# A change to a kernel

A Trainium2 kernel in raw Bass. Each change is traced through the code before it is run; then its result is given, and at the end why.

## The inputs

From the reference program:

~~~python
kernel_name = 'mk_sandwich_d2_jaxref_r8_966fe1'
~~~

The reference program's inputs, by name, type and shape:

~~~text
L0_attn_hidden_states: float32 [2, 512, 512]
L0_attn_W_in: float32 [2048, 512]
L0_attn_conv_w: float32 [1024, 4]
L0_attn_conv_b: float32 [1024]
L0_attn_W_x: float32 [64, 1024]
L0_attn_W_dt: float32 [1024, 32]
L0_attn_b_dt: float32 [1024]
L0_attn_A_log: float32 [1024, 16]
L0_attn_D: float32 [1024]
L0_attn_W_out: float32 [512, 1024]
L0_ffn_gate_qweight: int32 [64, 1376]
L0_ffn_gate_scales: float16 [4, 1376]
L0_ffn_gate_zeros: int32 [4, 172]
L0_ffn_up_qweight: int32 [64, 1376]
L0_ffn_up_scales: float16 [4, 1376]
L0_ffn_up_zeros: int32 [4, 172]
L0_ffn_down_qweight: int32 [172, 512]
L0_ffn_down_scales: float16 [11, 512]
L0_ffn_down_zeros: int32 [11, 64]
L1_attn_Wq: float32 [512, 16, 32]
L1_attn_bq: float32 [16, 32]
L1_attn_Wk: float32 [512, 16, 1]
L1_attn_bk: float32 [16, 1]
L1_attn_Wv: float32 [512, 16, 1]
L1_attn_bv: float32 [16, 1]
L1_ffn_gate_w: float32 [512, 8]
L1_ffn_up_w: float32 [512, 1024]
L1_ffn_down_w: float32 [1024, 512]
L1_ffn_fc1_w: float32 [512, 256]
L1_ffn_fc2_w: float32 [256, 512]
L1_ffn_expert_w: float32 [256, 256]
L1_ffn_ln_gamma: float32 [512]
L1_ffn_ln_beta: float32 [512]
~~~

## The kernel

This version passes the check below. Parts that the changes do not touch are left out, as marked.

~~~python
import numpy as np
import concourse.bass as bass
from concourse import mybir
from contextlib import ExitStack
F32 = mybir.dt.float32
F16 = mybir.dt.float16
F32R = mybir.dt.float32r
I32 = mybir.dt.int32
ALU = mybir.AluOpType
ACT = mybir.ActivationFunctionType
AX = mybir.AxisListType
P = 128
NB = 2
L = 512
NT = L // P
H = 512
KH = H // P
DIN = 1024
DC = DIN // P
NS = 16
R = 32
KCONV = 4
INTER = 1376
IC = -(-INTER // P)
IPAD = IC * P
DH = 16
NH = 32
# ... lines 28 to 30 left out
NE = 8
HCS = 4
DBS = 3
SG = 4
GN = NS // SG
QP = GN * KH // 2
NCH = NB * DC
NPAIR = NCH * QP
BIG = 1e30
TINY = 1e-20
# ... lines 41 to 44 left out
POOL_C = (1, 4, 6)
def on_pool(i):
    return i % QP in POOL_C
def dve_c(i):
# ... lines 49 to 61 stand in the diff
    if cc + 2 < NCH and s == (1 if cc == DT_LATE else 0):
        items += [("dt", cc + 2)]
    return items + SIDE.get((cc, s), [])
def pair_of(item):
    for cc in range(NCH):
        for s in range(GN):
            if item in side_work(cc, s):
                return cc * QP + 2 * s
# ... lines 70 to 76 stand in the diff
    items += [("tr", "ffn", 0, t) for t in range(NT)]
    items += [("out", 1, t) for t in range(NT)]
    for i in range(IC):
        items += [("g", 0, i), ("u", 0, i)]
        if i == IC - 1:
            items += [("tr", "ffn", 1, t) for t in range(NT)]
# ... lines 83 to 90 left out
    for b in range(NB):
# ... lines 92 to 94 left out
        for i in range(MI):
            items += [("up", b, i)]
            if b == 0 and i == 1:
                items += [("tr", "att", 1, t) for t in range(NT)]
            if b == 0 and i == 2:
                items += [("qkv", 1)]
            if b == 0 and i == MI - 1:
# ... lines 102 to 112 stand in the diff
          down_in, fc1_in, fc2_in, exp_in, gamma_in, beta_in, out):
    WORK = pe_order()
    LN = ln_order()
    NG = len(LN)
    XN = {}
    for item in WORK:
# ... lines 119 to 124 left out
    with ExitStack() as ctx:
        def sem(name):
            return ctx.enter_context(nc.semaphore(name))
# ... lines 128 to 130 left out
        def at(name, kb, shape, dt=F32):
            return nc.alloc_sbuf_tensor_at(name, [P, *shape], dt, offset=base + int(kb * KB))
        x = at("x", 0, [NB * NT, H])
        ident = at("ident", 16, [P])
        meanmat = at("meanmat", 16.5, [64])
        shift = at("shift", 16.75, [1], I32)
        epst = at("epst", 16.78125, [2])
        bst = at("bst", 16.8125, [NT, 6])
        mv = at("mv", 17, [NG, NT, 2])
        std = at("std", 18, [NG, NT])
        rstd = at("rstd", 18.5, [NG, NT])
# ... lines 142 to 147 left out
        mask = at("mask", 26.875, [SG])
        wx = at("wx", 20, [DC, 64])
        wdt = at("wdt", 22, [DIN])
        par = at("par", 26, [3, DC])
        convw = at("convw", 26.125, [DC, KCONV])
        aneg = at("aneg", 26.25, [KH, DC, GN])
        w_x = at("w_x", 27, [KH, DIN])
        w_g = at("w_g", 43, [KH, DIN])
# ... lines 156 to 158 left out
        rep_dt = at("rep_dt", 91, [2, KH, L])
        rep_du = at("rep_du", 107, [2, KH, L])
        u0 = at("u0", 123, [DC, L])
        u1 = at("u1", 139, [DC, L])
        u = [u0, u1]
        g = at("g", 155, [DC, L])
        gated = [g, u0]
        dbu = at("dbu", 171, [DBS, 2, L])
# ... lines 167 to 172 stand in the diff
        sq = at("sq", 201, [L])
        rr = at("rr", 201, [L])
        ssmn = at("ssmn", 203, [L])
        dt_t = at("dt_t", 205, [L])
        obuf = [at("obuf0", 195, [NT, H]), at("obuf1", 141, [NT, H])]
        zr = at("zr", 59, [IPAD // 8], I32)
        zi = at("zi", 60, [IPAD], I32)
        zs = at("zs", 66, [IPAD], F16)
        zo = at("zo", 69, [IPAD])
        zdr = at("zdr", 75, [H // 8], I32)
        zdi = at("zdi", 76, [H], I32)
        zds = at("zds", 78, [H], F16)
        zdo = at("zdo", 79, [H])
        shifts = at("shifts", 81, [8], I32)
# ... lines 187 to 236 left out
        lat_hi = at("lat_hi", 195, [LAT, L], F32R)
        lat_lo = at("lat_lo", 199, [LAT, L], F32R)
        eo_hi = at("eo_hi", 97, [LAT, L], F32R)
        eo_lo = at("eo_lo", 101, [LAT, L], F32R)
# ... lines 241 to 250 stand in the diff
        ld_b = [[sem(f"ld_b{b}_{n}") for n in range(GN)] for b in range(NB)]
        ld_c = [[sem(f"ld_c{b}_{n}") for n in range(GN)] for b in range(NB)]
        ld_rdt = [sem(f"ld_rdt{n}") for n in range(2)]
        ld_rdu = [sem(f"ld_rdu{n}") for n in range(2)]
        rep_stored = sem("rep_stored")
# ... lines 256 to 262 left out
        a_ready = sem("a_ready")
        work_ready = sem("work_ready")
# ... lines 265 to 269 left out
        conv_ready = sem("conv_ready")
        u_ready = sem("u_ready")
        sq_ready = sem("sq_ready")
        sq_taken = sem("sq_taken")
# ... lines 274 to 280 stand in the diff
        gate_copied = [sem(f"gate_copied{b}") for b in range(NB)]
        eps_ready = sem("eps_ready")
        exp_done = sem("exp_done")
        bmul_done = sem("bmul_done")
# ... lines 285 to 326 left out
        def bank(item):
            return psum[:, RING + ring(item)[0], :]
        def taken_sem(item):
            return taken[ring(item)[0]]
        def wait_work(eng, item):
            eng.wait_ge(work_ready, WORK[item] + 1)
        def wait_taken(eng, item):
            eng.wait_ge(taken_sem(item), ring(item)[1] + 1)
# ... lines 335 to 339 left out
        @block.sync
        def _(sp_):
            def load(dst, src, s):
                sp_.dma_start(dst, src).then_inc(s, 16)
# ... lines 344 to 372 stand in the diff
            sp_.wait_ge(z_stored, 32)
            def store_bc(b):
                sp_.wait_ge(ssmn_ready, b + 1)
                sp_.dma_start(bc_dram[b], ssmn[R:R + 2 * NS, :]).then_inc(bc_stored, 16)
                sp_.wait_ge(bc_stored, 16 * (b + 1))
            def load_b(b, n):
                if b:
                    sp_.wait_ge(bmul_done, (DC - 1) * QP + 2 * n + 2)
                load(bc[:, n, :], bc_dram[b:b + 1, SG * n:SG * (n + 1), :].broadcast_to([P // SG, SG, L]), ld_b[b][n])
            def load_c(b, n):
                if b:
                    wait_c(sp_, (DC - 1) * QP + 2 * n + 1)
# ... lines 385 to 395 stand in the diff
                for k in range(KH):
                    load(rep_dt[:, cc % 2, k, :], spread(rep_dram[0, cc], k), ld_rdt[cc % 2])
                if cc >= 2:
                    sp_.wait_ge(bmul_done, (cc - 1) * QP)
# ... lines 400 to 410 stand in the diff
                store_rep(cc)
                load_rep(cc)
                if cc == DC - 2:
                    wait_taken(sp_, ("x", 1, DC - 1))
# ... lines 415 to 441 left out
            wait_taken(sp_, ("out", 0, NT - 1))
# ... lines 443 to 488 left out
        def _(pe):
            def start(item):
                used = ring(item)[1]
                if used:
                    pe.wait_ge(taken_sem(item), used)
            def turn(layer, b, t, src):
# ... lines 495 to 498 left out
                for k in range(KH):
                    last = pe.transpose(bank(item)[:, k * P:(k + 1) * P], src[:, n, k * P:(k + 1) * P], ident[:])
                last.then_inc(work_ready, 1)
            def product(item, parts, rows=P, cols=slice(0, L)):
                for n, (lhsT, rhs) in enumerate(parts):
                    last = pe.matmul(bank(item)[0:rows, cols], lhsT, rhs, start=(n == 0), stop=(n == len(parts) - 1))
# ... lines 505 to 512 left out
            def ssm_first(c):
                pe.wait_ge(u_ready, c + 1)
                last = pe.matmul(psum[0:2 * R, 0, :], wx[:, c, :], u0[:, c, :], start=(c == 0), stop=(c == DC - 1))
                if c == DC - 1:
                    last.then_inc(ssm_ready, 1)
            def ssm_second():
# ... lines 519 to 521 left out
                product(item, [(wx[:, c, :], u1[:, c, :]) for c in range(DC)], rows=2 * R).then_inc(work_ready, 1)
            def ms_part(b):
                item = ("ms", b)
                start(item)
                pe.wait_ge(sq_ready, b + 1)
                product(item, [(meanmat[0:2 * R, :], sq[0:2 * R, :])], rows=2 * R).then_inc(work_ready, 1)
            def dt_part(cc):
# ... lines 529 to 532 left out
                product(item, [(wdt[0:2 * R + 1, c * P:(c + 1) * P], ssmn[0:2 * R + 1, :])]).then_inc(work_ready, 1)
            def gate_part(b, c):
                item = ("gate", b, c)
                start(item)
                product(item, [(w_g[:, k, c * P:(c + 1) * P], xT[:, k, :]) for k in range(KH)])\
                    .then_inc(work_ready, 1)
            def out_part(b, t):
                item = ("out", b, t)
                start(item)
                product(item, [(gated[b][:, c, t * P:(t + 1) * P], wout[:, c, :]) for c in range(DC)])\
                    .then_inc(work_ready, 1)
            def qkv_part(b):
                pe.wait_ge(ld_att, 16 * 7)
                pe.wait_ge(wq_done, 2)
                for t in range(NT):
                    wait_taken(pe, ("tr", "att", b, t))
                start(("qkv", b))
                for t in range(NT):
# ... lines 551 to 578 stand in the diff
            for cc in range(NCH):
                b, c = divmod(cc, DC)
                for s in range(GN):
                    for item in side_work(cc, s):
# ... lines 583 to 586 left out
                        if item[0] == "x":
                            if item[2] == 0:
                                for t in range(NT):
                                    wait_taken(pe, ("tr", "ssm", 1, t))
# ... lines 591 to 601 left out
                    if s == 0:
# ... lines 603 to 605 left out
                        for k in range(KH):
                            last = pe.matmul(y_rows(k), diag[:, k * P // KH:(k + 1) * P // KH], u[b][:, c, :],
                                             start=True, stop=False)
                        last.then_inc(diag_used, 1)
                    i = cc * QP + 2 * s
                    if cc == 0 and s == 0:
                        pe.wait_ge(stk_ready, 1)
                    wait_c(pe, i + 1)
                    for k in range(KH):
                        last = pe.matmul(y_rows(k), stk[:], hc[:, (i + k // 2) % HCS, k % 2, :], start=False,
# ... lines 616 to 622 left out
            for b in range(NB):
                for t in range(NT):
                    wait_taken(pe, ("tr", "ffn", b, t))
                def down(i):
# ... lines 627 to 633 left out
                    for t in range(NT):
                        cols = slice(t * P, (t + 1) * P)
                        for n, (v, w) in enumerate(halves(it_hi[:, k % 2, cols], it_lo[:, k % 2, cols],
                                                          d_hi[:, i, :], d_lo[:, i, :])):
                            last = pe.matmul(psum[:, t, :], v, w, start=(i == 0 and n == 0),
# ... lines 639 to 674 left out
            for b in range(NB):
# ... lines 676 to 718 left out
                def moe_down(i):
# ... lines 720 to 727 left out
                    for t in range(NT):
                        tok = slice(t * P, (t + 1) * P)
                        for n, (v, w) in enumerate(halves(h2_hi[:, k % 2, tok], h2_lo[:, k % 2, tok],
                                                          moe_w["down"][1][:, i, :], moe_w["down"][2][:, i, :])):
                            last = pe.matmul(psum[:, t, :], v, w, start=(i == 0 and n == 0),
# ... lines 733 to 757 left out
        def _(dve):
            n_chain = [0]
            def link(ins):
                n_chain[0] += 1
                ins.then_inc(dve_chain, 1)
                dve.wait_ge(dve_chain, n_chain[0])
            def stats(group, tiles):
                n = LN[group]
                for j, tile in enumerate(tiles):
                    last = dve.bn_stats(bst[:, j, :], tile)
                link(last)
                for j in range(len(tiles)):
                    last = dve.bn_aggr(mv[:, n, j, :], bst[:, j, :])
                last.then_inc(stats_ready, 1)
                dve.wait_ge(stats_ready, n + 1)
            def inv_std(group, tiles):
                n = LN[group]
                dve.wait_ge(std_ready, n + 1)
# ... lines 776 to 779 left out
            def x_tiles(b):
                return [x[:, b * NT + t, :] for t in range(NT)]
# ... lines 782 to 788 left out
            def conv(b, c):
                item = ("x", b, c)
                dve.wait_ge(conv_ready, b * DC + c + 1)
                a, src = u[b][:, c, :], bank(item)
                for j in range(1, KCONV):
                    last = dve.scalar_tensor_tensor(a[:, j:], src[:, 0:L - j],
# ... lines 795 to 798 left out
                last.then_inc(taken_sem(item), 1)
# ... lines 800 to 812 left out
            def times_c(i):
# ... lines 814 to 816 left out
                if i % (DC * QP) < QP:
                    dve.wait_ge(ld_c[i // (DC * QP)][n], 16)
                free_hc(i)
                dve.tensor_tensor(hc[:, i % HCS], psum[:, two, :],
                                  bc[:, GN + n, :].unsqueeze(1).broadcast_to([P, 2, L]), ALU.mult)\
                    .then_inc(cmul_done, 1)
            def dt_sum(cc):
                item = ("dt", cc)
# ... lines 825 to 832 stand in the diff
                dve.wait_ge(gate_done, b * 2 + c // 4 + 1)
                dve.tensor_tensor(gated[b][:, c, :], gated[b][:, c, :], psum[:, Y_BANK, :], ALU.mult)\
                    .then_inc(y_taken, 1)
            def normed_ssm(b):
                dve.wait_ge(rr_ready, b + 1)
                dve.tensor_tensor(ssmn[0:64, :], ssm[0:64, :], rr[0:64, :], ALU.mult).then_inc(ssmn_ready, 1)
            def out_add(b):
                group = ("out", b)
                for t in range(NT):
                    link(dve.tensor_scalar(obuf[b][:, t, :], obuf[b][:, t, :], mean_of(group, t),
                                           rstd_of(group, t), ALU.subtract, ALU.mult))
                    dve.tensor_tensor(x[:, b * NT + t, :], x[:, b * NT + t, :], obuf[b][:, t, :], ALU.add)\
                        .then_inc(out_done, 1)
# ... lines 846 to 869 stand in the diff
                                       shifts[0:rows, :].unsqueeze(1).broadcast_to([rows, n, 8]),
                                       ALU.logical_shift_right))
# ... lines 872 to 889 stand in the diff
                if not on_pool(i):
# ... lines 891 to 902 stand in the diff
                    normed_ssm(1)
                if i == pair_of(("out", 0, NT - 1)) + 4:
                    for t in range(NT):
                        wait_taken(dve, ("out", 0, t))
                    stats(("out", 0), [obuf[0][:, t, :] for t in range(NT)])
# ... lines 908 to 911 left out
                    stats(("ffn", 0), x_tiles(0))
# ... lines 913 to 915 left out
            def unpack(i):
# ... lines 917 to 922 left out
                dve.tensor_tensor(w_gu[s][:], q_gu[s][:], s_gu[s][:], ALU.mult).then_inc(q_done, 1)
                dve.tensor_tensor(w_d[s][:], q_d[s][:], s_d[s][:], ALU.mult).then_inc(q_done, 1)
# ... lines 925 to 927 left out
            def low_turned(b):
                for t in range(NT):
# ... lines 930 to 932 left out
                    dve.tensor_tensor(xf_lo[b][:, :, cols], bank(item).rearrange("p (k t) -> p k t", k=KH),
                                      xf_hi[b][:, :, cols], ALU.subtract).then_inc(taken_sem(item), 1)
# ... lines 935 to 955 left out
            def ffn_stats16(b):
                dve.wait_ge(y16_done, NT * (b + 1))
                n = LN[("ffn16", b)]
                for t in range(NT):
                    last = dve.bn_stats(bst[:, t, :], y16[:, t, :])
                link(last)
                for t in range(NT):
                    last = dve.bn_aggr(mv[:, n, t, :], bst[:, t, :])
# ... lines 964 to 998 left out
            def att_add(b):
                group = ("atto", b)
                inv_std(group, NT)
                for t in range(NT):
                    last = dve.tensor_scalar(on[:, t, :], num[:, t, :], mean_of(group, t), rstd_of(group, t),
                                             ALU.subtract, ALU.mult)
                link(last)
                for t in range(NT):
                    x3 = x[:, b * NT + t, :].rearrange("p (d h) -> p d h", d=DH)
                    last = dve.tensor_tensor(x3, x3, on[:, t, :].unsqueeze(2).broadcast_to([P, DH, NH]), ALU.add)
# ... lines 1009 to 1036 left out
                norm_tile("ffn", 0, t, xnc)
# ... lines 1038 to 1052 left out
                    stats(("ffn", 1), x_tiles(1))
# ... lines 1054 to 1064 left out
                    norm_tile("ffn", 1, 0, xnc)
                    norm_tile("ffn", 1, 1, xnc)
            norm_tile("ffn", 1, 2, xnc)
            norm_tile("ffn", 1, 3, xnc)
# ... lines 1069 to 1169 left out
        def _(act):
            n_chain = [0]
            def link(ins):
                n_chain[0] += 1
                ins.then_inc(act_chain, 1)
                act.wait_ge(act_chain, n_chain[0])
            def root(group, tiles):
                n = LN[group]
                act.wait_ge(stats_ready, n + 1)
                link(act.activation(std[:, n, 0:tiles], mv[:, n, 0:tiles, 1], ACT.Ln, bias=epst[:, 0:1]))
                act.activation(rstd[:, n, 0:tiles], std[:, n, 0:tiles], ACT.Exp, scale=-0.5)\
                    .then_inc(std_ready, 1)
            def root16(b):
                act.wait_ge(stats_ready, LN[("ffn16", b)] + 1)
                act.activation(ve16[:, b, :, 1], ve16[:, b, :, 0], ACT.Sqrt).then_inc(std_ready, 1)
            def take_turned(layer, b, t, dst):
                item = ("tr", layer, b, t)
                wait_work(act, item)
                act.copy(dst[:, :, t * P:(t + 1) * P], bank(item).rearrange("p (k t) -> p k t", k=KH))\
                    .then_inc(taken_sem(item), 1)
            def keep_gate(b, c):
                item = ("gate", b, c)
                wait_work(act, item)
                act.copy(gated[b][:, c, :], bank(item)).then_inc(taken_sem(item), 1)
            def silu_gates(b, h):
                part = slice(4 * h, 4 * h + 4)
                for c in range(4 * h, 4 * h + 4):
                    wait_taken(act, ("gate", b, c))
                act.activation(gated[b][:, part, :], gated[b][:, part, :], ACT.Silu).then_inc(gate_done, 1)
            def silu_u(h):
                part = slice(4 * h, 4 * h + 4)
                for c in range(4 * h, 4 * h + 4):
                    wait_taken(act, ("x", 1, c))
                act.activation(u1[:, part, :], u1[:, part, :], ACT.Silu).then_inc(u_ready, 1)
            def conv_tap(b, c):
                item = ("x", b, c)
                wait_work(act, item)
                act.activation(u[b][:, c, :], bank(item), ACT.Identity, bias=par[:, 0, c:c + 1],
                               scale=convw[:, c, KCONV - 1:KCONV]).then_inc(conv_ready, 1)
            def conv_silu(c):
                wait_taken(act, ("x", 0, c))
                act.activation(u0[:, c, :], u0[:, c, :], ACT.Silu).then_inc(u_ready, 1)
# ... lines 1212 to 1226 stand in the diff
                act.activation(rr[0:64, :], bank(item)[0:64, :], ACT.Ln, bias=epst[0:64, 1:2])\
                    .then_inc(taken_sem(item), 1)
                wait_taken(act, item)
                act.activation(rr[0:64, :], rr[0:64, :], ACT.Exp, scale=-0.5).then_inc(rr_ready, 1)
# ... lines 1231 to 1238 stand in the diff
            def sp_log(cc):
                act.activation(dt_t[:], dt_t[:], ACT.Ln, bias=1.0).then_inc(sp_ready, 1)
            def d_matrix(cc):
                if cc:
# ... lines 1243 to 1248 left out
                        act.wait_ge(scan_done, i - 1)
                    else:
                        act.wait_ge(cmul_done, dve_c(i - 2))
            def decay(i):
# ... lines 1253 to 1260 stand in the diff
                                          scale=aneg[:, k, c, n:n + 1])
                last.then_inc(exp_done, 1)
            def take_out(b, t):
                item = ("out", b, t)
                wait_work(act, item)
# ... lines 1266 to 1300 stand in the diff
                    late = cc == DT_LATE
                    if q == 3 + late:
                        sp_abs(cc + 2)
                    if q == 4 + late:
                        sp_exp(cc + 2)
                    if q == 5 + late:
                        sp_log(cc + 2)
                for t in range(NT):
                    if i == pair_of(("tr", "ssm", 1, t)) + 3:
                        take_turned("ssm", 1, t, xT)
                    if i == pair_of(("out", 0, t)) + 4:
                        take_out(0, t)
                for c in range(DC):
                    if i == pair_of(("x", 1, c)) + 4:
# ... lines 1315 to 1327 stand in the diff
                if i == pair_of(("x", 1, 7)) + 6:
                    silu_u(1)
                if i == pair_of(("gate", 1, 3)) + 6:
# ... lines 1331 to 1337 stand in the diff
                    root(("out", 0), NT)
                if i == pair_of(("out", 0, NT - 1)) + 14:
                    root(("ffn", 0), NT)
            def high_weights(i):
                act.wait_ge(w_done, 2 * (i + 1))
                act.copy(gu_hi[:, i, :], w_gu[i % 3][:]).then_inc(whi_done, 1)
                act.copy(d_hi[:, i, :], w_d[i % 3][:]).then_inc(whi_done, 1)
# ... lines 1345 to 1356 left out
            def high_moe_weights(load_no, n, names):
                act.wait_ge(ld_moe[load_no], 16 * 3)
                for name in names:
                    w, w_hi, _ = moe_w[name]
                    act.copy(w_hi[:], w[:]).then_inc(mw_hi[n], 1)
            def high_moe_chunk(load_no, n, name, k):
                act.wait_ge(ld_moe[load_no], 16)
                w, w_hi, _ = moe_w[name]
                act.copy(w_hi[:, k], w[:, k]).then_inc(mw_hi[n], 1)
# ... lines 1366 to 1455 left out
            for b in range(NB):
# ... lines 1457 to 1467 left out
                for t in range(NT):
                    item = ("routed", b, t)
                    wait_work(act, item)
                    act.activation(rt[b][:, t, :], bank(item), ACT.Identity, scale=rw[:, b, t:t + 1])\
                        .then_inc(taken_sem(item), 1)
# ... lines 1473 to 1475 left out
                for i in range(MI):
# ... lines 1477 to 1492 left out
                    elif i == 1:
                        for t in range(NT):
                            root(("moeo", 0, t), 1)
            for name in ("moei", "moeo"):
                for t in range(NT):
                    root((name, 1, t), 1)
        @block.gpsimd
# ... lines 1500 to 1518 stand in the diff
                                   bc[:, n, :].unsqueeze(1).broadcast_to([P, 2, L]), ALU.mult).then_inc(bmul_done, 1)
            def times_c(i):
                n = i % QP // 2
                pool.wait_ge(scan_done, i + 1)
                if i % (DC * QP) < QP:
                    pool.wait_ge(ld_c[i // (DC * QP)][n], 16)
# ... lines 1525 to 1532 stand in the diff
                cc, q = divmod(i, QP)
                if on_pool(i):
# ... lines 1535 to 1540 stand in the diff
                s = i % 3
                pool.wait_ge(q_done, 2 * i + 2)
                pool.tensor_tensor(w_gu[s][:], w_gu[s][:], z_gu[s][:], ALU.subtract).then_inc(w_done, 1)
                pool.tensor_tensor(w_d[s][:], w_d[s][:], z_d[s][:], ALU.subtract).then_inc(w_done, 1)
# ... lines 1545 to 1551 left out
            def add_out(b, tiles):
                for t in tiles:
                    k = b * NT + t
                    pool.wait_ge(yn_done, k + 1)
                    pool.tensor_tensor(x[:, k, :], x[:, k, :], rt[b][:, t, :], ALU.add).then_inc(x_done, 1)
# ... lines 1557 to 1580 left out
def kernel(**inputs):
# ... lines 1582 to 1605 left out
    arrays = {
# ... lines 1607 to 1610 left out
        "shifts_in": np.tile(np.arange(8, dtype=np.int32) * 4, (P, 1)),
# ... lines 1612 to 1647 left out
~~~

## The check

Each version is built for the chip and then run in the instruction-level simulator with its race detector on. The run must end, and the outputs must be finite and agree with the reference within bounds. A version can fail by a data race, a semaphore race, a deadlock, NaN or inf, wrong values, a read of memory that it has not written, or a refusal by the build. The simulator fills memory that was never written with NaN and refuses most reads of bytes that still belong to an earlier tile.

## Change 1, to the kernel above

~~~diff
--- before.py
+++ after.py
@@ -49,13 +49,16 @@
     return sum(not on_pool(j) for j in range(i + 1))
 def pool_c(i):
     return sum(on_pool(j) for j in range(i + 1))
-SIDE = {(0, 1): [("tr", "ssm", 1, 0), ("tr", "ssm", 1, 1)], (0, 2): [("tr", "ssm", 1, 2), ("tr", "ssm", 1, 3)],
-        (0, 3): [("x", 1, 0)], (1, 1): [("x", 1, 1)], (1, 3): [("x", 1, 2)], (2, 1): [("x", 1, 3)],
-        (2, 3): [("x", 1, 4)], (3, 1): [("x", 1, 5)], (3, 3): [("x", 1, 6)], (4, 1): [("x", 1, 7)],
+SIDE = {(0, 1): [("gate", 0, 4)], (0, 2): [("gate", 0, 5)], (0, 3): [("gate", 0, 6)],
+        (1, 1): [("gate", 0, 7)], (1, 2): [("tr", "ssm", 1, 0), ("tr", "ssm", 1, 1)],
+        (1, 3): [("tr", "ssm", 1, 2), ("tr", "ssm", 1, 3)], (2, 1): [("x", 1, 0)],
+        (2, 2): [("x", 1, 1)], (2, 3): [("x", 1, 2)], (3, 1): [("x", 1, 3)], (3, 2): [("x", 1, 4)],
+        (3, 3): [("x", 1, 5)], (4, 0): [("x", 1, 6)], (4, 1): [("x", 1, 7)],
         (4, 3): [("gate", 1, 0)], (5, 1): [("ssm", 1)], (5, 2): [("gate", 1, 1)], (5, 3): [("ms", 1)],
         (6, 2): [("gate", 1, 2)], (6, 3): [("gate", 1, 3)], (7, 1): [("gate", 1, 4)], (7, 2): [("gate", 1, 5)],
         (7, 3): [("gate", 1, 6)], (8, 0): [("gate", 1, 7)], (8, 1): [("out", 0, 0)], (8, 3): [("out", 0, 1)],
         (9, 1): [("out", 0, 2)], (9, 3): [("out", 0, 3)]}
+GATES_FIRST = 4
 DT_LATE = DC - 2
 def side_work(cc, s):
     items = []
@@ -70,7 +73,8 @@
     return None
 def pe_order():
     items = [("tr", "ssm", 0, t) for t in range(NT)] + [("x", 0, c) for c in range(DC)]
-    items += [("ms", 0), ("gate", 0, 0), ("dt", 0), ("dt", 1)] + [("gate", 0, c) for c in range(1, DC)]
+    items += [("gate", 0, 0), ("ms", 0), ("dt", 0), ("dt", 1), ("gate", 0, 1)]
+    items += [("gate", 0, c) for c in range(2, GATES_FIRST)]
     for cc in range(NCH):
         for s in range(GN):
             items += side_work(cc, s)
@@ -102,11 +106,12 @@
                 items += [("tr", "moe", 1, t) for t in range(NT)]
     return {item: n for n, item in enumerate(items)}
 def ln_order():
-    groups = [("ssm", 0), ("ssm", 1), ("out", 0), ("ffn", 0), ("out", 1), ("ffn", 1)]
+    groups = [("ssm", 1), ("out", 0), ("ffn", 0), ("out", 1), ("ffn", 1)]
     for b in range(NB):
         groups += [("ffn16", b), ("att", b), ("atto", b), ("moe", b)]
     for b in range(NB):
         groups += [("moei", b, t) for t in range(NT)] + [("moeo", b, t) for t in range(NT)]
+    groups += [("ssm", 0)]
     return {g: n for n, g in enumerate(groups)}
 def build(nc, x_in, ident_in, meanmat_in, shift_in, shifts_in, w_in, conv_in, par_in, alog_in, wx_in, wdt_in,
           wout_in, qgu_in, qd_in, sgu_in, zgu_in, sd_in, zd_in, wq_in, wkv_in, bq_in, bkv_in, gate_in, up_in,
@@ -167,6 +172,8 @@
         al4 = at("al4", 171, [KH, DC, NS])
         am4 = at("am4", 173, [KH, DC, NS])
         du_t = at("du_t", 183, [L])
+        sel = at("sel", 185, [P // SG, SG])
+        sel1 = at("sel1", 185.5, [P // SG])
         xT = at("xT", 187, [KH, L])
         xn = at("xn", 195, [2, H])
         ssm = at("ssm", 199, [L])
@@ -241,10 +248,12 @@
         rt = [at("rt0", 35, [NT, H]), at("rt1", 171, [NT, H])]
         psum = ctx.enter_context(nc.psum_tensor("psum", [P, 8, L], F32))
         Y_BANK, RING = 4, 5
-        ld_x = [sem(f"ld_x{b}") for b in range(NB)]
+        ld_xt = [sem(f"ld_xt{t}") for t in range(NT)]
+        ld_x1 = sem("ld_x1")
+        ld_ident = sem("ld_ident")
         ld_const = sem("ld_const")
         ld_z = sem("ld_z")
-        ld_wx = [sem(f"ld_wx{k}") for k in range(KH)]
+        ld_wx = [sem(f"ld_wx{h}") for h in range(2)]
         ld_wg = sem("ld_wg")
         ld_ssmw = sem("ld_ssmw")
         ld_wout = sem("ld_wout")
@@ -274,7 +283,14 @@
         rr_ready = sem("rr_ready")
         ssmn_ready = sem("ssmn_ready")
         sp_ready = sem("sp_ready")
-        dt_ready = sem("dt_ready")
+        first_stats = sem("first_stats")
+        first_std = sem("first_std")
+        sel_ready = sem("sel_ready")
+        du0_ready = sem("du0_ready")
+        spread_done = sem("spread_done")
+        spread_dt = sem("spread_dt")
+        spread_du = sem("spread_du")
+        reset_done = sem("reset_done")
         dut_ready = sem("dut_ready")
         bias_ready = sem("bias_ready")
         stk_ready = sem("stk_ready")
@@ -344,29 +360,34 @@
             def spread(src, k):
                 return src[k * P // KH:(k + 1) * P // KH, :].rearrange("d n -> d () n")\
                     .broadcast_to([P // SG, SG, src.shape[1]])
-            load(x[:, 0:NT, :], x_in[0:L, :].rearrange("(t p) n -> p t n", p=P), ld_x[0])
-            load(ident[:], ident_in, ld_const)
+            for t in range(NT):
+                load(x[:, t, :], x_in[t * P:(t + 1) * P, :], ld_xt[t])
+                if t == 0:
+                    load(ident[:], ident_in, ld_ident)
+            def load_wx(h):
+                part = slice(h * DIN // 2, (h + 1) * DIN // 2)
+                load(w_x[:, :, part], w_in[:, part].rearrange("(k p) n -> p k n", p=P), ld_wx[h])
+            load_wx(0)
+            load(convw[:], conv_in.rearrange("p (c k) -> p c k", c=DC), ld_const)
+            load(par[:], par_in.rearrange("p (c k) -> p c k", c=3), ld_const)
+            load_wx(1)
+            load(wx[:], wx_in.rearrange("p (c k) -> p c k", c=DC), ld_ssmw)
             load(meanmat[0:64, :], meanmat_in, ld_const)
             load(shift[:], shift_in, ld_const)
-            load(convw[:], conv_in.rearrange("p (c k) -> p c k", c=DC), ld_const)
-            load(par[:], par_in.rearrange("p (c k) -> p c k", c=3), ld_const)
+            load(zr[0:2 * KH, :], zgu_in, ld_z)
+            load(zs[0:2 * KH, :], sgu_in, ld_z)
+            load(zdr[0:IC, :], zd_in, ld_z)
+            load(zds[0:IC, :], sd_in, ld_z)
+            load(shifts[:], shifts_in, ld_z)
             for k in range(KH):
                 load(al4[:, k].rearrange("p c n -> p (c n)"), spread(alog_in, k), ld_const)
-            for k in range(KH):
-                load(w_x[:, k, :], w_in[k * P:(k + 1) * P, 0:DIN], ld_wx[k])
-            load(wx[:], wx_in.rearrange("p (c k) -> p c k", c=DC), ld_ssmw)
+            load(w_g[:], w_in[:, DIN:2 * DIN].rearrange("(k p) n -> p k n", p=P), ld_wg)
             load(wdt[0:R, :], wdt_in, ld_ssmw)
             for c in range(DC):
                 sp_.dma_start(wdt[2 * R:2 * R + 1, c * P:(c + 1) * P],
                               par_in[:, DC + c:DC + c + 1].rearrange("p o -> o p"),
                               allow_slow_non_contiguous=True).then_inc(ld_ssmw, 16)
-            load(zr[0:2 * KH, :], zgu_in, ld_z)
-            load(zs[0:2 * KH, :], sgu_in, ld_z)
-            load(zdr[0:IC, :], zd_in, ld_z)
-            load(zds[0:IC, :], sd_in, ld_z)
-            load(shifts[:], shifts_in, ld_z)
-            load(x[:, NT:2 * NT, :], x_in[L:2 * L, :].rearrange("(t p) n -> p t n", p=P), ld_x[1])
-            load(w_g[:], w_in[:, DIN:2 * DIN].rearrange("(k p) n -> p k n", p=P), ld_wg)
+            load(x[:, NT:2 * NT, :], x_in[L:2 * L, :].rearrange("(t p) n -> p t n", p=P), ld_x1)
             sp_.wait_ge(z_done, 2)
             sp_.dma_start(zgu_dram, zo[0:2 * KH, :]).then_inc(z_stored, 16)
             sp_.dma_start(zd_dram, zdo[0:IC, :]).then_inc(z_stored, 16)
@@ -385,11 +406,11 @@
                 a = NS + SG * n
                 load(bc[:, GN + n, :], bc_dram[b:b + 1, a:a + SG, :].broadcast_to([P // SG, SG, L]), ld_c[b][n])
             def store_rep(cc):
-                sp_.wait_ge(dut_ready, 2 * cc + 1)
+                sp_.wait_ge(dut_ready, 2 * cc - 1)
                 sp_.dma_start(rep_dram[1, cc], du_t[:]).then_inc(rep_stored, 16)
-                sp_.wait_ge(dut_ready, 2 * cc + 2)
+                sp_.wait_ge(dut_ready, 2 * cc)
                 sp_.dma_start(rep_dram[0, cc], dt_t[:]).then_inc(rep_stored, 16)
-                sp_.wait_ge(rep_stored, 32 * (cc + 1))
+                sp_.wait_ge(rep_stored, 32 * cc)
             def load_rep(cc):
                 if cc >= 2:
                     sp_.wait_ge(exp_done, (cc - 1) * QP)
@@ -400,11 +421,7 @@
                 for k in range(KH):
                     load(rep_du[:, cc % 2, k, :], spread(rep_dram[1, cc], k), ld_rdu[cc % 2])
             store_bc(0)
-            load_b(0, 0)
-            load_c(0, 0)
-            store_rep(0)
-            load_rep(0)
-            for n in range(1, GN):
+            for n in range(GN):
                 load_b(0, n)
                 load_c(0, n)
             for cc in range(1, DC):
@@ -551,28 +568,52 @@
                     last = product(("qkv", b), [(xTa[b][:, k, t * P:(t + 1) * P], wqkv[:, k, :]) for k in range(KH)],
                                    cols=slice(t * QKV, (t + 1) * QKV))
                 last.then_inc(work_ready, 1)
-            pe.wait_ge(ld_const, 16 * 9)
+            pe.wait_ge(ld_ident, 16)
             for t in range(NT):
                 turn("ssm", 0, t, xn)
             for t in range(NT):
                 wait_taken(pe, ("tr", "ssm", 0, t))
-            for k in range(KH):
-                pe.wait_ge(ld_wx[k], 16)
+            def spread_chunk(src):
+                for k in range(KH):
+                    rows = slice(k * P // KH, (k + 1) * P // KH)
+                    last = pe.matmul(psum[:, k, :], sel[rows].rearrange("p d j -> p (d j)"), src[rows, :],
+                                     start=True, stop=True)
+                last.then_inc(spread_done, 1)
+            def gate_half(b, c, h):
+                item = ("gate", b, c)
+                if h == 0:
+                    start(item)
+                for k in range(2 * h, 2 * h + 2):
+                    last = pe.matmul(bank(item), w_g[:, k, c * P:(c + 1) * P], xT[:, k, :], start=(k == 0),
+                                     stop=(k == KH - 1))
+                if h == 1:
+                    last.then_inc(work_ready, 1)
             for c in range(DC):
+                if c % 4 == 0:
+                    pe.wait_ge(ld_wx[c // 4], 16)
                 x_part(0, c)
                 if c == 2:
                     pe.wait_ge(ld_ssmw, 16 * (2 + DC))
                 if c >= 2:
                     ssm_first(c - 2)
             ssm_first(DC - 2)
-            ssm_first(DC - 1)
-            ms_part(0)
             pe.wait_ge(ld_wg, 16)
             gate_part(0, 0)
+            ssm_first(DC - 1)
+            pe.wait_ge(ld_const, 16 * 8)
+            ms_part(0)
+            gate_half(0, 1, 0)
             pe.wait_ge(bias_ready, 2)
             dt_part(0)
             dt_part(1)
-            for c in range(1, DC):
+            gate_half(0, 1, 1)
+            pe.wait_ge(sel_ready, 1)
+            wait_taken(pe, ("dt", 0))
+            spread_chunk(dt_t)
+            pe.wait_ge(du0_ready, 1)
+            pe.wait_ge(spread_dt, 2)
+            spread_chunk(du_t)
+            for c in range(2, GATES_FIRST):
                 gate_part(0, c)
             def y_rows(k):
                 return psum[k * P // KH:(k + 1) * P // KH, Y_BANK, :]
@@ -825,8 +866,6 @@
                 dve.wait_ge(sp_ready, cc + 1)
                 dve.scalar_tensor_tensor(dt_t[:], bank(item), 0.0, dt_t[:], ALU.max, ALU.add)\
                     .then_inc(taken_sem(item), 1)
-                wait_taken(dve, item)
-                dve.nop().then_inc(dt_ready, 1)
             def take_y(cc):
                 b, c = divmod(cc, DC)
                 dve.wait_ge(nsum_done, GN * (cc + 1))
@@ -846,24 +885,30 @@
                 dve.wait_ge(out_done, NT * (b + 1))
             dve.memset(epst[:, 0:1], EPS).then_inc(eps_ready, 1)
             dve.memset(epst[:, 1:2], EPS_RMS).then_inc(eps_ready, 1)
-            dve.wait_ge(ld_x[0], 16)
-            stats(("ssm", 0), x_tiles(0))
-            inv_std(("ssm", 0), NT)
-            for t in range(NT):
+            def first_of(t):
+                dve.wait_ge(ld_xt[t], 16)
+                link(dve.bn_stats(bst[:, t, :], x[:, t, :]))
+                dve.bn_aggr(mv[:, LN[("ssm", 0)], t, :], bst[:, t, :]).then_inc(first_stats, 1)
+            def first_norm(t):
+                dve.wait_ge(first_stats, t + 1)
+                dve.wait_ge(first_std, t + 1)
                 norm_tile("ssm", 0, t, xn)
+            first_of(0)
+            first_of(1)
+            first_norm(0)
+            first_of(2)
+            first_norm(1)
+            first_of(3)
+            first_norm(2)
+            first_norm(3)
             dve.memset(ssmn[64:65, :], 1.0).then_inc(bias_ready, 1)
             dve.memset(wdt[R:2 * R, :], 0.0).then_inc(bias_ready, 1)
-            dve.wait_ge(ld_const, 16 * 9)
+            dve.wait_ge(ld_ident, 16)
+            link(dve.tensor_reduce(sel1[:], ident[:].rearrange("p (k d) -> p d k", k=KH), AX.X, ALU.add))
+            dve.tensor_copy(sel[:], sel1[:].unsqueeze(2).broadcast_to([P, P // SG, SG])).then_inc(sel_ready, 1)
             dve.tensor_reduce(mask[:], ident[:].rearrange("p (d j) -> p j d", j=SG), AX.X, ALU.add)
             link(dve.tensor_reduce(stk[:], ident[:].rearrange("p (d j) -> p d j", j=SG), AX.X, ALU.add))
-            link(dve.tensor_tensor(am4[:].rearrange("p k c n -> p (k c n)").rearrange("p (m j) -> p m j", j=SG),
-                                   al4[:].rearrange("p k c n -> p (k c n)").rearrange("p (m j) -> p m j", j=SG),
-                                   mask[:].unsqueeze(1).broadcast_to([P, KH * DC * GN, SG]), ALU.mult))
-            dve.tensor_reduce(aneg[:].rearrange("p k c g -> p (k c g)"),
-                              am4[:].rearrange("p k c n -> p (k c n)").rearrange("p (m j) -> p m j", j=SG),
-                              AX.X, ALU.add).then_inc(stk_ready, 1)
-            dve.wait_ge(ld_z, 16 * 5)
-            for words, rows, width, scales, raw, done in ((zr, 2 * KH, IPAD, zs, zi, zo), (zdr, IC, H, zds, zdi, zdo)):
+            def zero_points(words, rows, width, scales, raw, done):
                 n = width // 8
                 link(dve.tensor_tensor(raw[0:rows, :].rearrange("p (a b) -> p a b", b=8),
                                        words[0:rows, :].unsqueeze(2).broadcast_to([rows, n, 8]),
@@ -872,18 +917,44 @@
                 link(dve.tensor_scalar(raw[0:rows, :], raw[0:rows, :], 15, None, ALU.bitwise_and))
                 dve.scalar_tensor_tensor(done[0:rows, :], raw[0:rows, :], 1.0, scales[0:rows, :], ALU.add,
                                          ALU.mult).then_inc(z_done, 1)
+            def own_decay():
+                flat = am4[:].rearrange("p k c n -> p (k c n)").rearrange("p (m j) -> p m j", j=SG)
+                link(dve.tensor_tensor(flat,
+                                       al4[:].rearrange("p k c n -> p (k c n)").rearrange("p (m j) -> p m j", j=SG),
+                                       mask[:].unsqueeze(1).broadcast_to([P, KH * DC * GN, SG]), ALU.mult))
+                dve.tensor_reduce(aneg[:].rearrange("p k c g -> p (k c g)"), flat, AX.X, ALU.add)\
+                    .then_inc(stk_ready, 1)
             for c in range(DC):
+                if c == 0:
+                    dve.wait_ge(ld_const, 16 * 8)
                 conv(0, c)
-            dve.wait_ge(ld_x[1], 16)
-            stats(("ssm", 1), x_tiles(1))
+                if c == 1:
+                    dve.wait_ge(ld_z, 16 * 5)
+                    zero_points(zr, 2 * KH, IPAD, zs, zi, zo)
+                if c == 2:
+                    zero_points(zdr, IC, H, zds, zdi, zdo)
+                if c == 3:
+                    own_decay()
+                if c == 5:
+                    dve.wait_ge(ld_x1, 16)
+                    stats(("ssm", 1), x_tiles(1))
+            def spread_out(dst, done):
+                dve.tensor_copy(dst[:, 0, 2:4, :], psum[:, 2:4, :]).then_inc(done, 1)
+            dve.wait_ge(sq_ready, 1)
+            link(dve.tensor_copy(ssm[0:64, :], psum[0:64, 0, :]))
             normed_ssm(0)
+            dve.wait_ge(a_ready, 1)
+            dve.tensor_scalar(aneg[:], aneg[:], -1.0, -TINY, ALU.mult, ALU.min).then_inc(a_ready, 1)
             inv_std(("ssm", 1), NT)
             norm_tile("ssm", 1, 0, xn)
             norm_tile("ssm", 1, 1, xn)
-            dve.wait_ge(a_ready, 1)
-            dve.tensor_scalar(aneg[:], aneg[:], -1.0, -TINY, ALU.mult, ALU.min).then_inc(a_ready, 1)
             dt_sum(0)
-            dt_sum(1)
+            wait_taken(dve, ("dt", 0))
+            dve.tensor_tensor(du_t[:], dt_t[:], u0[:, 0, :], ALU.mult).then_inc(du0_ready, 1)
+            dve.wait_ge(spread_done, 1)
+            spread_out(rep_dt, spread_dt)
+            dve.wait_ge(spread_done, 2)
+            spread_out(rep_du, spread_du)
             for i in range(NPAIR):
                 cc, q = divmod(i, QP)
                 scan(i)
@@ -891,12 +962,14 @@
                     times_c(i)
                 if cc and q == 1:
                     take_y(cc - 1)
+                if i == 1:
+                    dt_sum(1)
                 if cc + 2 < NCH and q == (6 if cc == DT_LATE else 5):
                     dt_sum(cc + 2)
                 for c in range(DC):
                     if i == pair_of(("x", 1, c)) + 4:
                         conv(1, c)
-                if i == 3:
+                if i == pair_of(("tr", "ssm", 1, 0)) + 3:
                     norm_tile("ssm", 1, 2, xn)
                     norm_tile("ssm", 1, 3, xn)
                 if i == pair_of(("ms", 1)) + 2:
@@ -1212,15 +1285,15 @@
             def square(b):
                 if b == 0:
                     act.wait_ge(ssm_ready, 1)
+                    act.activation(sq[0:64, :], psum[0:64, 0, :], ACT.Square).then_inc(sq_ready, 1)
                 else:
-                    wait_work(act, ("ssm", 1))
-                src = psum[0:64, 0, :] if b == 0 else bank(("ssm", 1))[0:64, :]
-                act.copy(ssm[0:64, :], src).then_inc(sq_taken, 1)
-                last = act.activation(sq[0:64, :], src, ACT.Square).then_inc(sq_ready, 1)
-                if b:
-                    act.wait_ge(sq_ready, b + 1)
-                    act.wait_ge(sq_taken, b + 1)
-                    act.nop().then_inc(taken_sem(("ssm", 1)), 1)
+                    item = ("ssm", 1)
+                    wait_work(act, item)
+                    act.copy(ssm[0:64, :], bank(item)[0:64, :]).then_inc(sq_taken, 1)
+                    act.activation(sq[0:64, :], bank(item)[0:64, :], ACT.Square).then_inc(sq_ready, 1)
+                    act.wait_ge(sq_ready, 2)
+                    act.wait_ge(sq_taken, 1)
+                    act.nop().then_inc(taken_sem(item), 1)
             def inv_rms(b):
                 item = ("ms", b)
                 wait_work(act, item)
@@ -1231,8 +1304,11 @@
             def sp_abs(cc):
                 item = ("dt", cc)
                 wait_work(act, item)
-                if cc:
-                    act.wait_ge(rep_stored, 32 * cc)
+                if cc == 1:
+                    act.wait_ge(spread_done, 1)
+                    act.wait_ge(du0_ready, 1)
+                if cc > 1:
+                    act.wait_ge(rep_stored, 32 * (cc - 1))
                 link(act.activation(dt_t[:], bank(item), ACT.Abs))
             def sp_exp(cc):
                 link(act.activation(dt_t[:], dt_t[:], ACT.Exp, scale=-1.0))
@@ -1253,8 +1329,11 @@
                 cc, q = divmod(i, QP)
                 c, n = cc % DC, q // 2
                 free_pair(i)
-                if q == 0:
-                    act.wait_ge(ld_rdt[cc % 2], 16 * KH * (cc // 2 + 1))
+                if i == 0:
+                    act.wait_ge(reset_done, 1)
+                    act.wait_ge(spread_du, 2)
+                if cc and q == 0:
+                    act.wait_ge(ld_rdt[cc % 2], 16 * KH * ((cc + 1) // 2))
                 for e in range(2):
                     k = 2 * (q % 2) + e
                     last = act.activation(psum[:, 2 * (i % 2) + e, :], rep_dt[:, cc % 2, k, :], ACT.Exp,
@@ -1266,35 +1345,50 @@
                 act.copy(obuf[b][:, t, :], bank(item)).then_inc(taken_sem(item), 1)
             act.preload_act_table_set(LOG_EXP)
             act.wait_ge(eps_ready, 2)
-            root(("ssm", 0), NT)
-            for t in range(NT):
+            def first_root(t):
+                n = LN[("ssm", 0)]
+                act.wait_ge(first_stats, t + 1)
+                link(act.activation(std[:, n, t:t + 1], mv[:, n, t, 1:2], ACT.Ln, bias=epst[:, 0:1]))
+                act.activation(rstd[:, n, t:t + 1], std[:, n, t:t + 1], ACT.Exp, scale=-0.5).then_inc(first_std, 1)
+            first_root(0)
+            first_root(1)
+            first_root(2)
+            take_turned("ssm", 0, 0, xT)
+            first_root(3)
+            for t in range(1, NT):
                 take_turned("ssm", 0, t, xT)
+            act.wait_ge(ld_const, 16 * 8)
             conv_tap(0, 0)
             for c in range(DC):
                 if c + 1 < DC:
                     conv_tap(0, c + 1)
                 conv_silu(c)
+            square(0)
             act.preload_act_table_set(LOG_EXP)
+            inv_rms(0)
+            keep_gate(0, 0)
             act.wait_ge(stk_ready, 1)
             act.activation(aneg[:], aneg[:], ACT.Exp).then_inc(a_ready, 1)
             d_matrix(0)
-            square(0)
-            inv_rms(0)
             root(("ssm", 1), NT)
-            keep_gate(0, 0)
             sp_abs(0)
             sp_exp(0)
             sp_log(0)
             keep_gate(0, 1)
-            sp_abs(1)
-            sp_exp(1)
-            sp_log(1)
+            act.wait_ge(spread_done, 1)
+            act.copy(rep_dt[:, 0, 0:2, :], psum[:, 0:2, :]).then_inc(spread_dt, 1)
+            act.wait_ge(spread_done, 2)
+            act.copy(rep_du[:, 0, 0:2, :], psum[:, 0:2, :]).then_inc(spread_du, 1)
             act.wait_ge(a_ready, 2)
             for i in range(NPAIR):
                 cc, q = divmod(i, QP)
                 decay(i)
-                if i < DC - 2:
-                    keep_gate(0, i + 2)
+                if i == 1:
+                    sp_abs(1)
+                    sp_exp(1)
+                    sp_log(1)
+                if i in (2, 3):
+                    keep_gate(0, i)
                 if q == 4 and cc + 1 < NCH:
                     d_matrix(cc + 1)
                 if cc + 2 < NCH:
@@ -1315,13 +1409,15 @@
                         conv_tap(1, c)
                     if i == pair_of(("gate", 1, c)) + 4:
                         keep_gate(1, c)
+                    if c >= GATES_FIRST and i == pair_of(("gate", 0, c)) + 3:
+                        keep_gate(0, c)
                 if i == pair_of(("ssm", 1)) + 4:
                     square(1)
                 if i == pair_of(("ms", 1)) + 3:
                     inv_rms(1)
                 if i == 7:
                     silu_gates(0, 0)
-                if i == 2 * QP + 1:
+                if i == 2 * QP + 4:
                     silu_gates(0, 1)
                 if i == pair_of(("x", 1, 3)) + 6:
                     silu_u(0)
@@ -1331,7 +1427,7 @@
                     silu_gates(1, 0)
                 if i == pair_of(("gate", 1, 7)) + 6:
                     silu_gates(1, 1)
-                if i in (7, 2 * QP + 1, pair_of(("x", 1, 3)) + 6, pair_of(("x", 1, 7)) + 6,
+                if i in (7, 2 * QP + 4, pair_of(("x", 1, 3)) + 6, pair_of(("x", 1, 7)) + 6,
                          pair_of(("gate", 1, 3)) + 6, pair_of(("gate", 1, 7)) + 6):
                     act.preload_act_table_set(LOG_EXP)
                 if i == pair_of(("out", 0, NT - 1)) + 6:
@@ -1500,19 +1596,23 @@
         def _(pool):
             def dt_times_u(cc):
                 b, c = divmod(cc, DC)
-                pool.wait_ge(dt_ready, cc + 1)
-                if cc:
-                    pool.wait_ge(rep_stored, 32 * cc)
+                wait_taken(pool, ("dt", cc))
+                if cc == 1:
+                    pool.wait_ge(spread_done, 2)
+                if cc > 1:
+                    pool.wait_ge(rep_stored, 32 * (cc - 1))
                 pool.tensor_tensor(du_t[:], dt_t[:], u[b][:, c, :], ALU.mult).then_inc(dut_ready, 1)
-                pool.wait_ge(dut_ready, 2 * cc + 1)
+                pool.wait_ge(dut_ready, 2 * cc - 1)
                 pool.memset(dt_t[:, 0:1], BIG).then_inc(dut_ready, 1)
             def times_b(i):
                 cc, q = divmod(i, QP)
                 n, k = q // 2, 2 * (q % 2)
                 if i >= DBS:
                     pool.wait_ge(scan_done, i - DBS + 1)
-                if q == 0:
-                    pool.wait_ge(ld_rdu[cc % 2], 16 * KH * (cc // 2 + 1))
+                if i == 0:
+                    pool.wait_ge(spread_du, 2)
+                if cc and q == 0:
+                    pool.wait_ge(ld_rdu[cc % 2], 16 * KH * ((cc + 1) // 2))
                 if cc % DC == 0 and q % 2 == 0:
                     pool.wait_ge(ld_b[cc // DC][n], 16)
                 pool.tensor_tensor(dbu[:, i % DBS], rep_du[:, cc % 2, k:k + 2, :],
@@ -1525,8 +1625,8 @@
                 pool.tensor_tensor(hc[:, i % HCS], hc[:, i % HCS],
                                    bc[:, GN + n, :].unsqueeze(1).broadcast_to([P, 2, L]), ALU.mult)\
                     .then_inc(pmul_done, 1)
-            dt_times_u(0)
-            dt_times_u(1)
+            pool.wait_ge(spread_dt, 2)
+            pool.memset(rep_dt[:, 0, :, 0:1], BIG).then_inc(reset_done, 1)
             for i in range(DBS):
                 times_b(i)
             for i in range(NPAIR):
@@ -1535,6 +1635,8 @@
                     times_c(i)
                 if i + DBS < NPAIR:
                     times_b(i + DBS)
+                if i == 1:
+                    dt_times_u(1)
                 if cc + 2 < NCH and q == (7 if cc == DT_LATE else 6):
                     dt_times_u(cc + 2)
             for i in range(IC):
~~~

### Trace

1. Hunks in order.
- SIDE and `GATES_FIRST = 4`: batch-0 gates 4..7 move into the pair loop; batch-1 transposes and x items 0..6 move later.
- `pe_order`: gate 0 before ms 0; gates 1..3 before the loop.
- `ln_order`: ("ssm", 0) goes last.
- Buffers: `sel` (185), `sel1` (185.5).
- Semaphores: `ld_xt`, `ld_x1`, `ld_ident`, two `ld_wx`, `first_*`, `sel_ready`, `du0_ready`, `spread_*`, `reset_done`; `dt_ready` goes.
- SP: loads reordered, rep chunk 0 no longer goes through DRAM, counts shifted by one chunk.
- PE: split gate 1, `spread_chunk` into banks 0..3.
- DVE: per-tile first norm, interleaved zero points, ssm copy, spread copies, `dt_sum(1)` at i = 1.
- ACT: `first_root`, `square`, `sp_abs` waits, `decay` waits, keep_gate places, silu at 2*QP+4.
- Pool: `dt_times_u` waits, `reset_done` memset.

2. Space. `du_t` is 2 KiB at 183..185. `sel` is 32*4*4 = 512 B at 185..185.5, `sel1` is 128 B, `xT` starts at 187. The printed early buffers leave this gap free; `rt1` at 171 belongs to the last phase. `mv` still holds 5+8+16+1 = 30 groups, 960 B.

3. Load counts. `ld_const` now has convw, par, meanmat, shift and four al4: 8, matching `16 * 8`. ident has its own wait in PE and DVE. `ld_ssmw` is wx, wdt and 8 rows: 10 = 2 + DC. `ld_z` is 5. `ld_wx[c // 4]` covers columns 0..511 and 512..1023, as x_part slices them. ACT reaches ident in `d_matrix(0)` after `stk_ready`, raised by DVE after its `ld_ident` wait.

4. First norm. DVE order: of0, of1, norm0, of2, norm1, of3, norm2, norm3. ACT: root0, root1, root2, take 0, root3, takes 1..3. Can they block? root2 needs first_stats 3, given before norm1. norm2 needs first_std 3 and its xn slot; take 0 depends only on norm0. root3 needs of3, which precedes norm2. No cycle. `bst` reuse at c == 5 follows `first_norm(3)`'s wait for first_stats 4. `stats(("ssm", 1))` now has LN 0, waits stats_ready 1, and root gives std_ready 1: consistent, since ssm 0 uses neither semaphore.

5. Ring. Banks are 5..7, three slots; the printed `ring(item)[1]` use fits slot n % 3 and turn n // 3, though its definition is left out. tr 0..3, x 4..11, gate0 12, ms0 13, dt0 14, dt1 15, gate1 16, gate2 17, gate3 18. PE's finishing order is the same, because `gate_half(0, 1, 1)` increments after dt1. The half-open gate1 is in slot 1, dt0 in 2, dt1 in 0, so no other `start` touches its bank. Its start needs ms0 taken, which `inv_rms(0)` does from ms work alone.

6. Bank 0 before the spread. ACT squares bank 0, raises sq_ready; DVE waits for it, copies to ssm with link, and later takes dt0. PE's `wait_taken(pe, ("dt", 0))` therefore follows both reads. ACT and DVE do not read bank 0 together. `sq_taken` is now raised only for b = 1, matching `wait_ge(sq_taken, 1)`.

7. Spread values. `sel1[p, d]` sums ident over k: 1 where p % 32 == d. `sel` repeats it over j, so lhsT rows 32k..32k+31 give output row 4d+j = src row 32k+d. `spread(src, k)` gave the same layout. Are the operands legal? Both start at partition 0/32/64/96, which the TensorE page of the Trainium skill lists as row-tile starts. Different row tiles of one tiling mode must not write the same PSUM bank and quadrant at the same time; here bank k differs per tile. `sel_ready` covers the selector and its source `sel1` is linked.

8. Spread ordering. The du spread waits `spread_dt` 2, raised once by ACT (banks 0, 1) and once by DVE (banks 2, 3); disjoint banks avoid the PSUM page's collision. `decay(0)` writes bank 0 after `spread_du` 2. Does `decay(1)` read rep_dt planes 2 and 3 unguarded? `reset_done` comes from Pool after spread_dt 2, so no. du is made from clean dt before the BIG column is written, and only rep_dt gets BIG, as before. Pool's first dbu write over al4/am4 waits spread_du 2, after `own_decay`.

9. dt_t and du_t. `sp_abs(1)` overwrites dt_t after spread_done 1 and du0_ready 1: both readers closed. `dt_times_u(1)` overwrites du_t after spread_done 2. dut_ready becomes 1, then 2; SP waits 2cc-1 = 1 and 2cc = 2; rep_stored reaches 32. `sp_abs(2)` waits 32*(2-1). Chunk 15 similarly waits 32*14. ld_rdt: cc=1 slot 1 first load, (2)//2 = 1; cc=2 slot 0 first load, 3//2 = 1; cc=3 gives 2; cc=15 gives 8. All agree.

10. Start of the loop. gate3 (n 18, slot 0) needs dt1 taken, which DVE does only at i = 1, while PE has not begun summing. Does DVE get there? hc slots 0 and 1 are fresh, ACT at i = 1 does sp_abs/exp/log(1) on finished dt1, and Pool needs only scan_done. Yes. ACT at i = 2 takes gate2, which PE issued before gate3. At i = 3 it takes gate3, then sp_abs(2), served by PE at (0,0); its rep_stored 32 needs Pool i = 1 only. No cycle.

11. Middle trips. dt2 19, gates4-6 20-22, dt3 23, gate7 24, tr0 25, tr1 26, tr2 27, tr3 28. tr1 needs dt3 taken at DVE i = 13; PE has summed pairs up to 11, and hc slot 13 % 4 needs pair 9. tr2 at pair 14 waits for DVE's norm at i = 12+3 = 15: pair 15 needs hc of pair 11, already summed, and tr0, tr1 are done. tr3 needs tr0 taken, ACT i = 15. x0 at pair 18 needs ACT i = 17, which needs at most pair 13 of the sums. x6 (n 38) needs x4 taken at i = 32; hc needs pair 28 and PE has summed up to 31. x7 needs x5 at i = 34, pair 30: free. ssm 1 at pair 42 follows silu_u(1) at i = 40.

12. xT reuse. Could take_turned of batch 1 overwrite xT under a late gate? ACT waits work of tr0 (n 25), after gate7 (n 24) in PE completion order; the TensorE page states matmuls complete in program order. Gates 4..7 are kept at i = 5, 7, 9, 13, before the silu at 20; gates 0..3 before 7. take_y(0) at i = 9 and take_y(4) at i = 41 find gate_done.

13. wout's load waits x(1, 7), taken at i = 38, well before chunk 6 at i = 48. Whether the left-out branch passes item[1] to gate_part cannot be seen; gate items already go through it.

14. No fault was found. The riskiest new access is the reuse of banks 0..3 for the spread around ssm and the first decay; `wait_taken(pe, ("dt", 0))`, `spread_dt` 2, `spread_du` 2 and `reset_done` close it. The forecast is a pass; what doubt remains lies in the left-out lines.

Verdict before the run: it passes the check (chance of passing: 84 in 100).

### Result

The version passed the check. It also gave the right result on a Trainium2 chip.

## Why change 1 passed

A near version failed with a data race:

~~~text
PsumBankConflict: PSUM bank conflict (core 0): Activation READ(psum) and the earlier PE WRITE(psum) both use PSUM bank 7, partitions 0-31, and nothing orders them: the earlier instruction is PE instruction #67 and engine Activation is only synchronized with PE instructions through #65.
Prior Instruction I-726 :  PE Matmult out=[dt.float32@psum_set+3584:[[4096, 128], [1, 512]]] in=[dt.float32@xT_86_set+1536:[[2048, 128], [1, 512]], dt.float32@w_g_71_set+3200:[[4096, 128], [1, 128]]] start_tensor_calc=False stop_tensor_calc=True tile_size=(128, 128) tile_position=(0, 0)  update:S[work_ready]++1
[cut]
~~~

From that version to this one:

~~~diff
--- before.py
+++ after.py
@@ -51,8 +51,8 @@
     return sum(on_pool(j) for j in range(i + 1))
 SIDE = {(0, 1): [("gate", 0, 4)], (0, 2): [("gate", 0, 5)], (0, 3): [("gate", 0, 6)],
-        (1, 1): [("gate", 0, 7), ("tr", "ssm", 1, 0), ("tr", "ssm", 1, 1)],
-        (1, 2): [("tr", "ssm", 1, 2), ("tr", "ssm", 1, 3)], (1, 3): [("x", 1, 0)], (2, 1): [("x", 1, 1)],
-        (2, 2): [("x", 1, 2)], (2, 3): [("x", 1, 3)], (3, 1): [("x", 1, 4)], (3, 2): [("x", 1, 5)],
-        (3, 3): [("x", 1, 6)], (4, 1): [("x", 1, 7)],
+        (1, 1): [("gate", 0, 7)], (1, 2): [("tr", "ssm", 1, 0), ("tr", "ssm", 1, 1)],
+        (1, 3): [("tr", "ssm", 1, 2), ("tr", "ssm", 1, 3)], (2, 1): [("x", 1, 0)],
+        (2, 2): [("x", 1, 1)], (2, 3): [("x", 1, 2)], (3, 1): [("x", 1, 3)], (3, 2): [("x", 1, 4)],
+        (3, 3): [("x", 1, 5)], (4, 0): [("x", 1, 6)], (4, 1): [("x", 1, 7)],
         (4, 3): [("gate", 1, 0)], (5, 1): [("ssm", 1)], (5, 2): [("gate", 1, 1)], (5, 3): [("ms", 1)],
         (6, 2): [("gate", 1, 2)], (6, 3): [("gate", 1, 3)], (7, 1): [("gate", 1, 4)], (7, 2): [("gate", 1, 5)],
@@ -74,5 +74,5 @@
 def pe_order():
     items = [("tr", "ssm", 0, t) for t in range(NT)] + [("x", 0, c) for c in range(DC)]
-    items += [("gate", 0, 0), ("ms", 0), ("gate", 0, 1), ("dt", 0), ("dt", 1)]
+    items += [("gate", 0, 0), ("ms", 0), ("dt", 0), ("dt", 1), ("gate", 0, 1)]
     items += [("gate", 0, c) for c in range(2, GATES_FIRST)]
     for cc in range(NCH):
@@ -970,5 +970,5 @@
                     if i == pair_of(("x", 1, c)) + 4:
                         conv(1, c)
-                if i == pair_of(("tr", "ssm", 1, 0)) + 2:
+                if i == pair_of(("tr", "ssm", 1, 0)) + 3:
                     norm_tile("ssm", 1, 2, xn)
                     norm_tile("ssm", 1, 3, xn)
@@ -1332,5 +1332,4 @@
                 if i == 0:
                     act.wait_ge(reset_done, 1)
-                if i == 1:
                     act.wait_ge(spread_du, 2)
                 if cc and q == 0:
~~~

`work_ready` is one count for all PE items. `wait_work` waits for `WORK[item] + 1`, so the order in `pe_order` must equal the order in which PE increments. The split gate is the easy place to break it: only `gate_half(0, 1, 1)` increments, after `dt_part(0)` and `dt_part(1)`. The passing list has dt0 14, dt1 15, gate1 16, and `keep_gate(0, 1)` waits for 17, which only the gate's last matmul can bring.

The near version listed gate1 before the dt items: gate1 14, slot 2, bank 7; dt0 15; dt1 16. PE still finished gate1 third, so `keep_gate(0, 1)` waited for 15, which dt0 already gave. The message fits: `psum_set+3584` is 7*512, bank 7; `xT` offset 1536 is k = 3; `w_g` offset 3200 is 3*1024 + 128, so k = 3, c = 1. That is gate1's last matmul, PE #67. ACT was ordered only through #65, which fits dt1, whose count of 16 `sp_abs(0)` had waited for. The reader is likely `keep_gate(0, 1)`, since the message gives no Activation instruction here.

The deciding rule, that a counter value names an item only if list and increments agree, comes from the code. The PSUM page adds that two engines on one bank and quadrant collide.

The trace in hindsight. The forecast was right. Step 5 decided it: it numbered dt0 14, dt1 15, gate1 16 and matched them to the late increment of `gate_half(0, 1, 1)`. Step 14 ranked the spread of banks 0..3 as riskiest, while the near version broke at the split gate.

Step 10 has one false claim, "Pool needs only scan_done". By then Pool also waits for `wait_taken(pool, ("dt", cc))`, `spread_done` 2, and the `ld_b` and `ld_c` loads. These are all served, so its finding of no cycle holds.

The ring definition and the branch that calls `gate_part` were left out, so steps 5 and 13 leaned on unseen lines; the simulator and chip passes settle that doubt.

To carry over. When one item's matmuls are split around others on an engine that counts finished items with a single semaphore, compare the item list with the order of the increments, since each consumer's wait value and bank come from the list.
